# A change to a kernel

A Trainium2 kernel in raw Bass. Each change is traced through the code before it is run; then its result is given, and at the end why.

## The inputs

The reference program's inputs, by name, type and shape:

~~~text
x: float32 [4, 1024, 1024]
fside_BxSxS_0: float32 [4, 1024, 1024]
cond_512: float32 [4, 256]
L0_cond_w: float32 [1024]
L0_cond_u: float32 [1024]
L0_ffn_workspace: float32 [16, 1024]
L0_ffn_compete_w: float32 [16, 1024]
L0_ffn_compete_b: float32 [16]
L0_ffn_write_w: float32 [1024, 1024]
L0_ffn_write_b: float32 [1024]
L0_ffn_in_proj_w: float32 [3072, 1024]
L0_ffn_in_proj_b: float32 [3072]
L0_ffn_out_proj_w: float32 [1024, 1024]
L0_ffn_out_proj_b: float32 [1024]
L0_ffn_ig_w: float32 [1, 1024]
L0_ffn_ig_b: float32 [1]
L0_ffn_norm_pre_w: float32 [1024]
L0_ffn_norm_post_w: float32 [1024]
~~~

## The kernel

This version passes the check below. Parts that the changes do not touch are left out, as marked.

~~~python
import concourse.bass as bass
from concourse import mybir
from contextlib import ExitStack
fp32 = mybir.dt.float32
bf16 = mybir.dt.bfloat16
# ... lines 6 to 11 stand in the diff
S, K = 16, 4
H = C // 64
NC = C // P
NT = B * NC
BS = B * S
HS = H * S
HP = H // 2
Q = 4
TQ = T // Q
# ... lines 21 to 23 left out
BIG = 3.0e38
SCALE = 0.125
def wait(eng, sem, count):
    if not (isinstance(count, int) and count <= 0):
        eng.wait_ge(sem, count)
def exists(n):
    return not isinstance(n, int) or 0 <= n < NT
def over_tiles(eng, body, lag):
    fill = 4
    for n in range(fill):
        body(n, n % 2)
    with eng.Fori(fill // 2, NT // 2 - 1) as j:
        for p in range(2):
# ... lines 37 to 43 stand in the diff
            return ctx.enter_context(nc.sbuf_tensor(name, shape, dt))
        def sem(name):
            return ctx.enter_context(nc.semaphore(name))
        x0T_d = nc.dram_tensor("x0T_scratch", [NT, P, T], fp32).ap()
        x1T_d = nc.dram_tensor("x1T_scratch", [NT, P, C], fp32).ap()
# ... lines 49 to 59 stand in the diff
        gain = sb("gain", [P, B, NC])
# ... lines 61 to 72 stand in the diff
            return work[:, at:at + n]
        banks = [ctx.enter_context(nc.psum_tensor(f"bank{i}", [P, 2 * 512], fp32)) for i in range(4)]
        decay = sb("decay", [P, NT])
        decay2 = banks[3][:, 512:512 + NT]
        cin = sem("const_in")
        c_id = sem("const_ident")
# ... lines 79 to 81 left out
        cwraw = cut(18432, NC * S)
        cond_sems = []
        cond_ctx = ExitStack()
        def csem(name):
            cond_sems.append(cond_ctx.enter_context(nc.semaphore(name)))
            return cond_sems[-1]
# ... lines 88 to 90 left out
        rbuf = [cut(1024 * i, T) for i in (2, 3, 15)]
        def constants_sp(sp):
# ... lines 93 to 99 stand in the diff
            sp.dma_start(kbuf[1], kT[1, :, :]).then_inc(k_in[1], 16)
            for n in (1, 2):
                sp.dma_start(rbuf[n], xT[n, :, :]).then_inc(r_in[n], 16)
        def constants_pool(pool):
# ... lines 104 to 106 left out
            pool.wait_ge(c_id, 3)
            nc.gpsimd.affine_select(out=ident[:], in_=ident[:], compare_op=ALU.not_equal, fill=1.0, base=0,
# ... lines 109 to 115 stand in the diff
            def step(ins):
                n[0] += 1
                ins.then_inc(c_dve, 1)
                dve.wait_ge(c_dve, n[0])
            step(nc.vector.memset(tiny[:, 0:1], -1e-8))
# ... lines 121 to 132 stand in the diff
                                         ALU.mult))
# ... lines 134 to 142 left out
            step(nc.vector.tensor_tensor(decay2, decay[:], decay[:], ALU.mult))
# ... lines 144 to 151 stand in the diff
            act.wait_ge(c_dve, 10)
            nc.scalar.activation(small[:, 4:8], small[:, 0:4], ACT.Exp, scale=-1.0).then_inc(c_act, 1)
# ... lines 154 to 159 left out
        den = [cut(1024 * i, T) for i in (12, 13)]
        x0T = cut(14336, T)
# ... lines 162 to 168 stand in the diff
        dg_ok, ekv_ok, euv_ok = csem("diag_ok"), csem("ekv_ok"), csem("euv_ok")
        prek_ok, prev_ok, gfk_ok, gfv_ok = csem("prek_ok"), csem("prev_ok"), csem("gfk_ok"), csem("gfv_ok")
        sumk_ok, den_ok, guard_ok, l2_ok = csem("sumk_ok"), csem("den_ok"), csem("guard_ok"), csem("l2_ok")
# ... lines 172 to 180 stand in the diff
                    if n + 2 < NT:
                        wait(sp, ekv_ok, n + 1)
                        wait(sp, euv_ok, n + 1)
                        sp.dma_start(kbuf[p], kT[n + 2, :, :]).then_inc(k_in[p], 16)
# ... lines 185 to 195 stand in the diff
                nc.scalar.preload_act_table_set("natural_log_exp_and_others")
                constants_act(act)
                for i in range(NT + 3):
# ... lines 199 to 216 left out
                    if 0 <= i - 3 < NT:
                        n = i - 3
                        wait(act, nat_ok, n + 1)
                        nc.scalar.activation(xres[:, n, :, :].rearrange("p a c -> p (a c)"), ps_nat[:, :],
# ... lines 221 to 227 stand in the diff
                        wait(act, den_ok, i - 1)
# ... lines 229 to 246 left out
            def _(dve):
# ... lines 248 to 251 left out
                def forward(v, d2, done):
                    nc.vector.tensor_tensor_scan(v[:, od], d2, v[:, od], 0.0, ALU.mult, ALU.add).then_inc(done, 1)
# ... lines 254 to 259 stand in the diff
                        d = decay[:, n:n + 1]
# ... lines 261 to 285 left out
                            .then_inc(x0_ok, 1)
# ... lines 287 to 297 stand in the diff
                for i in range(NT + 2):
# ... lines 299 to 318 left out
            def _(pe):
# ... lines 320 to 324 left out
                for n in range(NT + 1):
# ... lines 326 to 352 left out
                    if n > 0:
                        c = (n - 1) % NC
# ... lines 355 to 371 stand in the diff
        kkz = cut(8192, 1024).rearrange("p (h b s) -> p h b s", h=HP, b=B)
# ... lines 373 to 375 left out
        Amat = cut(10240, 4096).rearrange("p (i h x) -> p i h x", i=2, h=HP)
# ... lines 377 to 383 stand in the diff
        sbrow, obrow = [brows[0:1, :], brows[32:33, :]], [brows[64:65, :], brows[96:97, :]]
# ... lines 385 to 404 left out
            return (k % 2, k // 2) if k < 6 else (k % 4, 0)
# ... lines 406 to 421 stand in the diff
            ss_ps, kn_ok, vn_ok, kt_ps, vt_ps = (hsem(x) for x in ("ssq_ps", "kk_nat", "vv_nat", "kkT_ps", "vvT_ps"))
            prod_ps, ev_a, ev_d, sb_ps, sb_ok = (hsem(x) for x in ("prod_ps", "ev_act", "ev_dve", "sb_ps", "sb"))
# ... lines 424 to 432 left out
            def keep_warm(ps, n):
                for _ in range(n):
                    nc.tensor.matmul(ps[:, 0:512], ident[:], xres[:, 0, 0:4, :], start=True, stop=True)
            with nc.Block() as block:
                @block.sync
                def _(sp):
                    def piece(slot, w, i):
# ... lines 440 to 445 stand in the diff
                            half = slice(CH * h, CH * h + CH)
                            sp.dma_start(obrow[h], wo_b[half].rearrange("(o c) -> o c", o=1)).then_inc(c_in, 16)
                            sp.dma_start(ws[64 * h:64 * h + 64, :], work_t[:, half]).then_inc(c_in, 16)
                        sp.dma_start(npb, npost.rearrange("(o c) -> o c", o=1).broadcast_to([P, C])).then_inc(c_in, 16)
# ... lines 450 to 456 stand in the diff
                        piece(slot, w, i)
# ... lines 458 to 481 left out
                        sp.wait_ge(st_a[i], 16 * 2)
# ... lines 483 to 517 stand in the diff
                                last = nc.tensor.matmul(
# ... lines 519 to 522 left out
                    def unfold(ps, src, done):
                        for j in range(4):
                            last = nc.tensor.transpose(ps[:, j * P:(j + 1) * P], src[:, j * P:(j + 1) * P], ident[:])
                        last.then_inc(done, 1)
                    for i in range(2):
# ... lines 528 to 533 stand in the diff
                            last = nc.tensor.matmul(psT[64 * h:64 * h + 64, 0:1], ident[:, 64 * k:64 * k + 64],
# ... lines 535 to 543 stand in the diff
                        project(psK, wsT, i, slot, kk_ps)
# ... lines 545 to 586 left out
                def copy_product(eng, copy, i):
# ... lines 588 to 596 left out
                    else:
# ... lines 598 to 606 left out
                        if held:
                            eng.wait_ge(b_out[t][slot], 32 * held)
                            copy(stageB[slot], ps[64:P, :]).then_inc(done, 1)
                @block.gpsimd
# ... lines 611 to 634 stand in the diff
                    nc.scalar.activation(hstat[:, 1:2], psT[:, 0:1], ACT.Ln, bias=tiny[:, 2:3], scale=1.0 / C)\
                        .then_inc(ln_ok, 1)
# ... lines 637 to 701 stand in the diff
                        for h in range(2):
# ... lines 703 to 715 left out
        x1s = [cut(4096 + 1024 * i, 1024) for i in (0, 1)]
# ... lines 717 to 719 left out
        x1T, lp = cut(8192, C), cut(9216, P)
# ... lines 721 to 724 left out
        def tail(t):
            first = t == 0
            junk = junks[t]
            def tsem(name):
                return stage_sem(tail_sems, f"tail_{name}")
# ... lines 730 to 733 left out
            bias_ok, mat_in = tsem("bias"), tsem("matrices_in")
            at_ps, at_ev, o_ps, y_ok, ssq_ok, ln_ok, rs_ok, x1_ok = (
                tsem(v) for v in ("attT_ps", "attT", "out_ps", "y", "ssq", "ln", "rstd", "x1"))
            saved = tsem("x1_saved")
            if first:
# ... lines 739 to 744 stand in the diff
                for k in range(4):
# ... lines 746 to 759 stand in the diff
                            wait(sp, fin, m + 1)
                            sp.dma_start(out[m, :, :], x1s[p]).then_inc(x1_out[p], 16)
# ... lines 762 to 765 left out
                    def step(b, tc, m, p):
                        if not (isinstance(m, int) and m == 0):
                            wait(sp, sc_ps, m - 1)
                            load_x(sp, t, b, tc, m, p)
                        if exists(m - 4):
                            store(m - 4, p)
                        if exists(m - 2):
# ... lines 773 to 781 stand in the diff
                                    step(b, j * 2 + p, j * 2 + (b * NC + p), p)
# ... lines 783 to 808 left out
                def _(pe):
# ... lines 810 to 820 left out
                    def body(m, p):
                        if exists(m + 1):
                            scores(m + 1, 1 - p, 0)
                        if exists(m):
                            wait(pe, att_ok, m + 1)
                            wait(pe, at_ev, m)
                            for k in range(2):
# ... lines 828 to 833 stand in the diff
# ... lines 834 to 836 left out
                            for k in range(2):
                                for h in range(2):
                                    cols = slice(512 * h, 512 * h + 512)
                                    last = nc.tensor.matmul(ps_o[:, cols], attT[:, k * P:(k + 1) * P],
                                                            Bmat[k][:, i, cols], start=(k == 0), stop=(k == 1),
                                                            skip_group_check=True)
                            last.then_inc(o_ps, 1)
# ... lines 844 to 849 stand in the diff
                                                        x1T[:, c * P:(c + 1) * P], start=(c < Q), stop=(c >= Q),
                                                        skip_group_check=True)
                            last.then_inc(l_ps, 1)
                        if first and exists(m - 1):
                            wait(pe, x1_ok, m)
                            for c in range(NC):
                                last = nc.tensor.transpose(ps_x[:, c * P:(c + 1) * P],
                                                           x1s[1 - p][:, c * P:(c + 1) * P], ident[:])
# ... lines 858 to 867 stand in the diff
# ... lines 868 to 878 left out
                    def body(m, p):
                        if exists(m):
# ... lines 881 to 887 left out
                            nc.vector.tensor_tensor(att.rearrange("p (h s) -> p h s", h=H), e3,
                                                    rcp.rearrange("p (h o) -> p h o", o=1)
                                                    .broadcast_to([P, H, S]), ALU.mult).then_inc(att_ok, 1)
                        if first and exists(m - 3):
# ... lines 892 to 899 stand in the diff
# ... lines 900 to 907 left out
                        if exists(m - 1):
                            wait(dve, rs_ok, m)
# ... lines 910 to 922 stand in the diff
# ... lines 923 to 925 left out
                    def body(m, p):
                        if exists(m):
# ... lines 928 to 933 stand in the diff
                            wait(act, ssq_ok, m)
                            nc.scalar.activation(stat[:, 1:2], stat[:, 0:1], ACT.Ln, bias=tiny[:, 2:3],
                                                 scale=1.0 / C).then_inc(ln_ok, 1)
                            wait(act, ln_ok, m)
                            nc.scalar.activation(stat[:, 2:3], stat[:, 1:2], ACT.Exp, scale=-0.5).then_inc(rs_ok, 1)
                        if exists(m + 1):
                            expo(m + 1, 1 - p)
                        if first and exists(m - 2):
                            wait(act, l_ps, m - 1)
                            nc.scalar.activation(lp, ps_l, ACT.Copy).then_inc(lp_ok, 1)
                        if first and exists(m - 1):
                            q = stat2[1 - p]
                            wait(act, x1_ok, m)
                            wait(act, l_ok, m - 2)
                            nc.scalar.activation(junk, x1s[1 - p], ACT.Square, accum_out=q[:, 0:1])\
                                .then_inc(ssq2_ok, 1)
                            wait(act, ssq2_ok, m)
                            nc.scalar.activation(q[:, 1:2], q[:, 0:1], ACT.Ln, bias=tiny[:, 2:3],
                                                 scale=1.0 / C).then_inc(ln2_ok, 1)
                            wait(act, ln2_ok, m)
                            nc.scalar.activation(q[:, 2:3], q[:, 1:2], ACT.Exp, scale=-0.5).then_inc(rs2_ok, 1)
                            wait(act, xt_ps, m)
                            wait(act, l_ps, m - 1)
                            wait(act, x1T_out, (m - 1) * 16)
                            nc.scalar.activation(x1T, ps_x[:, :], ACT.Copy).then_inc(xt_ev, 1)
# ... lines 959 to 965 stand in the diff
                        for s in head_sems.values():
                            pool.sem_clear(s)
                        def body(m, p):
# ... lines 969 to 975 stand in the diff
                        def body(m, p):
                            wait(pool, x1_ok, m + 1)
                            wait(pool, xo_in[p], (m // 2 + 1) * 16)
# ... lines 979 to 984 stand in the diff
                cond_ctx.close()
            tail(t)
def kernel(**inputs):
# ... lines 988 to 991 left out
    def cols(v, rep=1):
        return np.tile(v.reshape(-1, P).T, (1, rep))
# ... lines 994 to 998 left out
    arrays = {
# ... lines 1000 to 1004 left out
        "u_cols": cols(i["L0_cond_u"], B),
# ... lines 1006 to 1012 stand in the diff
        "wk_T": chunked(ipw[C:2 * C].T),
# ... lines 1014 to 1017 left out
        "wo_T": chunked(i["L0_ffn_out_proj_w"].T),
# ... lines 1019 to 1025 stand in the diff
        fed[f"in_{name}"] = a
# ... lines 1027 to 1031 left out
~~~

## The check

Each version is built for the chip and then run in the instruction-level simulator with its race detector on. The run must end, and the outputs must be finite and agree with the reference within bounds. A version can fail by a data race, a semaphore race, a deadlock, NaN or inf, wrong values, a read of memory that it has not written, or a refusal by the build. The simulator fills memory that was never written with NaN and refuses most reads of bytes that still belong to an earlier tile.

## Change 1, to the kernel above

~~~diff
--- before.py
+++ after.py
@@ -6,6 +6,7 @@
 ALU = mybir.AluOpType
 ACT = mybir.ActivationFunctionType
 AXX = mybir.AxisListType.X
+AXXY = mybir.AxisListType.XY
 P = 128
 B, T, C = 4, 1024, 1024
 TD = 256
@@ -37,7 +38,7 @@
             body(j * 2 + p, p)
     for n in range(NT - 2, NT + lag):
         body(n, n % 2)
-def build(nc, xT, kT, x, cond, w_cols, u_cols, work_t, cw_cols, npre_cols, cb_col, wr_T, wr_b, wq, wk_T,
+def build(nc, xT, kT, x, cond, w_cols, u_cols, work_t, cw_cols, npre_cols, npost_cols, cb_col, wr_T, wr_b, wq, wk_T,
           wv_T, bq_cols, bk_cols, bv_cols, wo_T, wo_b, npost, out):
     with ExitStack() as ctx:
         def sb(name, shape, dt=fp32):
@@ -49,11 +50,14 @@
         A_d = nc.dram_tensor("A_scratch", [B, HP, P, NC * 32], fp32).ap()
         Bm_d = nc.dram_tensor("B_scratch", [B, 2, P, C], fp32).ap()
         sb_d = nc.dram_tensor("score_bias_scratch", [B, HP, 32], fp32).ap()
+        xn_d = [nc.dram_tensor(f"x{t}_natural_scratch", [2 * B * T, C // 2], fp32).ap() for t in range(2)]
+        xn_out = [[sem("x0_natural_out")], [sem("x1_natural_out_even"), sem("x1_natural_out_odd")]]
         xres = sb("xres", [P, NT, NC, P])
         ident = sb("ident", [P, P])
         cwz = sb("cwz", [P, NC, 32])
         sumsq_w = sb("sumsq_w", [P, 32])
-        fold = sb("fold", [P, S])
+        fold = sb("fold", [P, 2, S])
+        dup = sb("dup", [P, Q, 2, S])
         rows = sb("rows", [P, P])
         ones_row, head0_row = rows[0:1, :], [rows[64:65, :], rows[96:97, :]]
         tiny = sb("tiny", [P, 4])
@@ -61,12 +65,18 @@
         ucol = sb("ucol", [P, NT])
         wcol = sb("wcol", [P, NT])
         small = sb("small", [P, 32])
-        cbcol = sb("cbcol", [BS, 1])
+        cbcol = sb("cbcol", [P, 1])
+        npostc = sb("npostc", [P, NC])
         bqc = sb("bqc", [P, HP])
         bkc = sb("bkc", [P, HP])
         bvc = sb("bvc", [P, HP])
         nprec = sb("nprec", [P, NC])
-        top8 = sb("top8", [BS, 24])
+        top8 = sb("top8", [P, 16])
+        idx8 = sb("idx8", [P, 8], mybir.dt.uint32)
+        gidx = sb("gidx", [P, K], mybir.dt.uint32)
+        base = sb("base", [P, 2])
+        lgT = sb("lgT", [P, T])
+        rstd = sb("rstd", [P, TQ])
         hstat = sb("hstat", [P, 4])
         work = sb("work", [P, 18944])
         def cut(at, n):
@@ -93,7 +103,7 @@
             sp.dma_start(kbuf[0], kT[0, :, :]).then_inc(k_in[0], 16)
             sp.dma_start(condb.rearrange("p (b d) -> p b d", b=B),
                          cond.rearrange("(o b) d -> o b d", o=1).broadcast_to([P, B, TD])).then_inc(cin, 16)
-            for dst, src in ((wcol[:], w_cols), (ucol[:], u_cols), (cwraw, cw_cols), (nprec[:], npre_cols),
+            for dst, src in ((wcol[:], w_cols), (ucol[:], u_cols), (cwraw, cw_cols), (nprec[:], npre_cols), (npostc[:], npost_cols),
                              (cbcol[:], cb_col), (bqc[:], bq_cols), (bkc[:], bk_cols), (bvc[:], bv_cols)):
                 sp.dma_start(dst, src).then_inc(cin, 16)
             sp.dma_start(rbuf[0], xT[0, :, :]).then_inc(r_in[0], 16)
@@ -109,7 +119,7 @@
                                     pattern=[[-1, P]], channel_multiplier=1).then_inc(c_id, 1)
             for q in range(Q):
                 nc.gpsimd.affine_select(out=fold[:], in_=fold[:], compare_op=ALU.not_equal, fill=1.0,
-                                        base=-32 * q, pattern=[[-1, S]], channel_multiplier=1).then_inc(c_id, 1)
+                                        base=-32 * q, pattern=[[0, 2], [-1, S]], channel_multiplier=1).then_inc(c_id, 1)
                 pool.wait_ge(c_id, 5 + q)
         def constants_dve(dve):
             n = [0]
@@ -121,12 +131,12 @@
             step(nc.vector.memset(tiny[:, 1:2], 1e-8))
             step(nc.vector.memset(tiny[:, 2:4], 1e-6))
             step(nc.vector.memset(cwz[:], 0.0))
-            step(nc.vector.memset(sumsq_w[:], 0.0))
-            step(nc.vector.memset(sumsq_w[:, S:S + 1], 1.0))
+            step(nc.vector.memset(sumsq_w[:], 1.0))
+            step(nc.vector.memset(base[0:32, 1:2], 0.25))
             step(nc.vector.memset(head0_row[0], 0.0))
             step(nc.vector.memset(head0_row[0].rearrange("o (b r) -> o b r", b=B)[:, :, 0:S], 1.0))
-            step(nc.vector.memset(top8[:, 8:16], BIG))
-            dve.wait_ge(cin, 9 * 16)
+            step(nc.vector.memset(base[32:64, 1:2], 2.0 * T + 0.25))
+            dve.wait_ge(cin, 10 * 16)
             step(nc.vector.tensor_reduce(small[:, 0:4], condb.rearrange("p (b d) -> p b d", b=B), AXX, ALU.add))
             step(nc.vector.tensor_tensor(cwz[:, :, 0:S], cwraw.rearrange("p (c s) -> p c s", c=NC),
                                          nprec[:].rearrange("p (c o) -> p c o", o=1).broadcast_to([P, NC, S]),
@@ -144,8 +154,16 @@
             step(nc.vector.tensor_copy(gain[:], g4))
             step(nc.vector.memset(head0_row[1], 0.0))
             step(nc.vector.memset(head0_row[1].rearrange("o (b r) -> o b r", b=B)[:, :, 0:S], 1.0))
+            step(nc.vector.memset(base[64:96, 1:2], 4.0 * T + 0.25))
+            step(nc.vector.memset(base[96:P, 1:2], 6.0 * T + 0.25))
+            dve.wait_ge(c_id, 4)
+            quarters = ident[:].rearrange("p (q r) -> p q r", q=Q)
+            step(nc.vector.tensor_reduce(base[:, 0:1], quarters[:, :, S:32], AXXY, ALU.add))
+            step(nc.vector.tensor_tensor(base[:, 0:1], base[:, 0:1], base[:, 1:2], ALU.add))
+            for h in range(2):
+                step(nc.vector.tensor_copy(dup[:, :, h, :], quarters[:, :, 0:S]))
         def constants_act(act):
-            act.wait_ge(cin, 9 * 16)
+            act.wait_ge(cin, 10 * 16)
             nc.scalar.activation(wcol[:], wcol[:], ACT.Exp).then_inc(c_act, 1)
             act.wait_ge(c_act, 1)
             nc.scalar.activation(wcol[:], wcol[:], ACT.Exp, scale=-1.0).then_inc(c_act, 1)
@@ -162,7 +180,7 @@
         diag = [cut(18432 + P * i, P) for i in (0, 1)]
         lgacc = cut(17408, B * TQ).rearrange("p (b t) -> p b t", b=B)
         ps_num, ps_den, ps_nat = banks[0], banks[1], banks[2]
-        ps_lg = banks[3][:, 0:TQ]
+        ps_lg, ps_ss = banks[3][:, 0:TQ], banks[3][:, TQ:2 * TQ]
         x0_out = csem("x0_out")
         kc_ok, ek_ok, eu_ok = csem("kc_ok"), csem("ek_ok"), csem("eu_ok")
         er_raw, er_ok, l1_ok = csem("er_raw"), csem("er_ok"), csem("l1_ok")
@@ -172,9 +190,16 @@
         s_ok, y_ok, euv_used, num_ok = csem("s_ok"), csem("y_ok"), csem("euv_used"), csem("num_ok")
         x0_ok, sq_ok, nat_ok, nat_ev = csem("x0_ok"), csem("sq_ok"), csem("nat_ok"), csem("nat_ev")
         lg_ok, lg_ev = csem("lg_ok"), csem("lg_ev")
+        rln_ok, rstd_ok = csem("rln_ok"), csem("rstd_ok")
         with nc.Block() as block:
             @block.sync
             def _(sp):
+                def store_natural(n):
+                    b, c = n // NC, n % NC
+                    wait(sp, nat_ev, n + 1)
+                    rows = xn_d[0].rearrange("(b u p h) c -> b h p u c", b=B, u=NC, h=2)
+                    sp.dma_start(rows[b, c // 4, :, :, c % 4 * P:c % 4 * P + P], xres[:, n, :, :])\
+                        .then_inc(xn_out[0][0], 16)
                 constants_sp(sp)
                 for n in range(NT):
                     p = n % 2
@@ -185,11 +210,15 @@
                     if n > 0 and n + 2 < NT:
                         wait(sp, s_ok, n)
                         sp.dma_start(rbuf[(n + 2) % 3], xT[n + 2, :, :]).then_inc(r_in[(n + 2) % 3], 16)
+                    if n > 1:
+                        store_natural(n - 2)
                     if n > 0:
                         wait(sp, x0_ok, n)
                         sp.dma_start(x0T_d[n - 1, :, :], x0T).then_inc(x0_out, 16)
+                store_natural(NT - 2)
                 wait(sp, x0_ok, NT)
                 sp.dma_start(x0T_d[NT - 1, :, :], x0T).then_inc(x0_out, 16)
+                store_natural(NT - 1)
                 sp.wait_ge(x0_out, 16 * NT)
             @block.scalar
             def _(act):
@@ -221,7 +250,11 @@
                                              ACT.Copy).then_inc(nat_ev, 1)
                         if n % NC == NC - 1:
                             wait(act, lg_ok, n + 1)
-                            nc.scalar.activation(lgacc[:, n // NC, :], ps_lg, ACT.Copy).then_inc(lg_ev, 1)
+                            wait(act, lg_ev, n // NC)
+                            nc.scalar.activation(rstd[:], ps_ss, ACT.Ln, bias=tiny[:, 2:3], scale=1.0 / C)\
+                                .then_inc(rln_ok, 1)
+                            wait(act, rln_ok, n // NC + 1)
+                            nc.scalar.activation(rstd[:], rstd[:], ACT.Exp, scale=-0.5).then_inc(rstd_ok, 1)
                     if i < NT:
                         wait(act, k_in[i % 2], (i // 2 + 1) * 16)
                         wait(act, euv_ok, i - 1)
@@ -254,6 +287,9 @@
                 def backward(v, d2, done):
                     back = v[:, ev][:, ::-1]
                     nc.vector.tensor_tensor_scan(back, d2, back, 0.0, ALU.mult, ALU.add).then_inc(done, 1)
+                def logits(b):
+                    wait(dve, rstd_ok, b + 1)
+                    nc.vector.tensor_tensor(lgacc[:, b, :], ps_lg, rstd[:], ALU.mult).then_inc(lg_ev, 1)
                 for n in range(NT + 1):
                     p = n % 2
                     if n < NT:
@@ -287,11 +323,14 @@
                     if n < NT:
                         wait(dve, prev_ok, 2 * n + 2)
                         backward(gfv, d2, gfv_ok)
+                        if n > NC and n % NC == 1:
+                            logits(n // NC - 1)
                         forward(gfv, d2, gfv_ok)
                         wait(dve, sumk_ok, n + 1)
                         wait(dve, lg_ok, n - 1)
                         nc.vector.scalar_tensor_tensor(den[p], eu[p], EXP_CAP, ps_den[:, :], ALU.min, ALU.add)\
                             .then_inc(den_ok, 1)
+                logits(B - 1)
             @block.gpsimd
             def _(pool):
                 constants_pool(pool)
@@ -355,17 +394,15 @@
                         wait(pe, sq_ok, n)
                         if c == 0:
                             wait(pe, lg_ev, (n - 1) // NC)
-                        for w, v, k in ((cwz[:, c, :], x0T, 0), (sumsq_w[:], den[1 - p], 1)):
+                        for ps, w, v in ((ps_lg, cwz[:, c, :], x0T), (ps_ss, sumsq_w[:], den[1 - p])):
                             for q in range(Q):
-                                last = nc.tensor.matmul(ps_lg[32 * q:32 * q + 32, :], w, v[:, q * TQ:(q + 1) * TQ],
-                                                        start=(c == 0 and k == 0), stop=(c == NC - 1 and k == 1),
-                                                        skip_group_check=True)
+                                last = nc.tensor.matmul(ps[32 * q:32 * q + 32, :], w, v[:, q * TQ:(q + 1) * TQ],
+                                                        start=(c == 0), stop=(c == NC - 1), skip_group_check=True)
                         last.then_inc(lg_ok, 1)
         CH = C // 2
         ring = [cut(at, 4096).rearrange("p (a c) -> p a c", a=4) for at in (0, 4096, 10240)]
-        lgT, repl, ew = cut(10240, 1032), cut(11272, 1032), cut(12304, T)
-        WTz = cut(8192, 1024).rearrange("p (t b s) -> p t b s", t=NC, b=B)
-        Xb = cut(9216, C)
+        rowsG = [cut(8192 + CH * k, CH) for k in range(K)]
+        Xb = cut(16384, CH)
         XbT = cut(14336, NC * BS).rearrange("p (c s) -> p c s", c=NC)
         wbb, tsum = cut(14848, CH), cut(15360, CH)
         nat = [cut(14336, CH), cut(14848, CH)]
@@ -377,7 +414,6 @@
         Bmat = [cut(at, 2048).rearrange("p (i x) -> p i x", i=2) for at in (14336, 0)]
         sbias = sb("sbias", [P, 2, HS])
         bias_in = [sem("score_bias_in_0"), sem("score_bias_in_1")]
-        lognat = cut(16384, NC * BS).rearrange("p (t x) -> p t x", t=NC)
         wsT = cut(16384, NC * BS).rearrange("p (c x) -> p c x", c=NC)
         ws, npb = cut(16896, CH), cut(17920, C)
         brows = cut(17408, CH)
@@ -406,16 +442,13 @@
         def head(t):
             def hsem(name):
                 return stage_sem(head_sems, f"head_{name}")
-            c_in, st_s = hsem("rows_in"), hsem("bias_out")
+            c_in, st_s = hsem("constants_in"), hsem("bias_out")
             w_in = [hsem(f"weights_in_{i}") for i in range(3)]
             wo_in = [hsem(f"wo_in_{i}") for i in range(4)]
             st_a = [hsem(f"A_out_{i}") for i in range(4)]
-            if t == 0:
-                lgt_ps, nat_rstd, nat_ln, lognat_ok = (
-                    hsem(x) for x in ("lgt_ps", "nat_rstd", "nat_ln", "lognat_ok"))
-            lgT_ps, lgT_ok, dtop, sel_ok, repl_ok = (hsem(x) for x in ("lgT_ps", "lgT_ok", "top", "sel", "repl"))
-            e4_ok, e_ok, mask_ok, w_ok, wt_ps = (hsem(x) for x in ("e4", "e", "mask", "W", "WT_ps"))
-            wtz0, wtz_ok, xb_ps, xb_a, xb_d = (hsem(x) for x in ("WTz0", "WTz", "Xb_ps", "Xb_act", "Xb_dve"))
+            lgt_ps, lgT_ok, dtop, sel_ok, idx_ok = (hsem(x) for x in ("lgt_ps", "lgT", "top", "sel", "index"))
+            g_in = [hsem(f"rows_in_{k}") for k in range(K)]
+            e4_ok, w4_ok, xb_ok = (hsem(x) for x in ("e4", "w4", "Xb"))
             xbt_ps, xbt_ok, wr_ps, t1_ok, t2_ok = (hsem(x) for x in ("XbT_ps", "XbT", "write_ps", "t1", "t2"))
             ssq_ok, ln_ok, rs_ok, ws_ok, wst_ps = (hsem(x) for x in ("ssq", "ln", "rstd", "ws", "wsT_ps"))
             wsT_ok, kk_ps, kz, kk_ok, vv_ps, vv_ok = (hsem(x) for x in ("wsT", "kk_ps", "kkz0", "kk", "vv_ps", "vv"))
@@ -440,6 +473,7 @@
                         sp.dma_start(ring[slot], w[:, 4 * i:4 * i + 4, :]).then_inc(w_in[slot], 16)
                     piece(0, wr_T, 0)
                     piece(1, wr_T, 1)
+                    piece(2, wk_T, 0)
                     if t == 0:
                         sp.wait_ge(lgt_ps, 1)
                         for h in range(2):
@@ -450,7 +484,7 @@
                     for h in range(2):
                         sp.dma_start(wbb[64 * h:64 * h + 64, :], wr_b[CH * h:CH * h + CH]
                                      .rearrange("(o c) -> o c", o=1).broadcast_to([BS, CH])).then_inc(c_in, 16)
-                    for slot, w, i, free, count in ((2, wk_T, 0, wt_ps, 1), (0, wk_T, 1, wr_ps, 1),
+                    for slot, w, i, free, count in ((0, wk_T, 1, wr_ps, 1),
                                                     (1, wv_T, 0, wr_ps, 2), (2, wv_T, 1, kk_ps, 1),
                                                     (0, wq, 0, kk_ps, 2), (1, wq, 1, vv_ps, 1)):
                         sp.wait_ge(free, count)
@@ -483,35 +517,18 @@
                 @block.tensor
                 def _(pe):
                     if t == 0:
-                        for i in range(2 * B):
-                            last = nc.tensor.transpose(psA[:, i * P:(i + 1) * P],
-                                                       lgacc[:, i // 2, (i % 2) * P:(i % 2 + 1) * P], ident[:])
+                        for b in range(B):
+                            for q in range(Q):
+                                last = nc.tensor.matmul(psB[32 * b:32 * b + 32, q * TQ:(q + 1) * TQ],
+                                                        dup[:, q, :, :], lgacc[:, b, :], start=True, stop=True,
+                                                        skip_group_check=True)
                         last.then_inc(lgt_ps, 1)
-                        pe.wait_ge(lognat_ok, B)
-                    for c in range(NC):
-                        last = nc.tensor.transpose(psB[0:BS, c * P:(c + 1) * P], lognat[:, c, :], ident[:])
-                    last.then_inc(lgT_ps, 1)
-                    keep_warm(psX, 5)
-                    pe.wait_ge(w_ok, 1)
-                    for c in range(NC):
-                        last = nc.tensor.transpose(psC[:, c * BS:(c + 1) * BS], ew[0:BS, c * P:(c + 1) * P],
-                                                   ident[0:BS, 0:BS])
-                    last.then_inc(wt_ps, 1)
-                    pe.wait_ge(wtz_ok, 1)
-                    for c in range(NC):
-                        for h in range(2):
-                            for b in range(B):
-                                last = nc.tensor.matmul(
-                                    psX[32 * b:32 * b + 32, 512 * h:512 * h + 512], WTz[:, c, b, :],
-                                    xres[:, b * NC + 4 * h:b * NC + 4 * h + 4, c, :],
-                                    start=(c == 0), stop=(c == NC - 1), skip_group_check=True)
-                    last.then_inc(xb_ps, 1)
-                    pe.wait_ge(xb_a, 1)
-                    pe.wait_ge(xb_d, 1)
-                    for c in range(NC):
-                        last = nc.tensor.transpose(psA[:, c * P:(c + 1) * P], Xb[:, c * P:(c + 1) * P], ident[:])
+                    keep_warm(psX, 8)
+                    pe.wait_ge(xb_ok, K)
+                    for j in range(4):
+                        last = nc.tensor.transpose(psA[:, j * P:(j + 1) * P], Xb[:, j * P:(j + 1) * P], ident[:])
                     last.then_inc(xbt_ps, 1)
-                    pe.wait_ge(xbt_ok, 1)
+                    pe.wait_ge(xbt_ok, 2)
                     def project(ps, xT, i, slot, done):
                         for c in range(4 * i, 4 * i + 4):
                             for q in range(Q):
@@ -528,6 +545,8 @@
                         pe.wait_ge(w_in[i], 16)
                         project(psW, XbT, i, i, wr_ps)
                     keep_warm(psX, 1)
+                    pe.wait_ge(t2_ok, 1)
+                    unfold(psC, tsum, wst_ps)
                     pe.wait_ge(ssq_ok, 1)
                     for h in range(2):
                         for k in range(2):
@@ -535,9 +554,6 @@
                                                     hstat[:, 0:1], start=(k == 0), stop=(k == 1),
                                                     skip_group_check=True)
                     last.then_inc(ss_ps, 1)
-                    keep_warm(psX, 1)
-                    pe.wait_ge(ws_ok, 2)
-                    unfold(psC, ws, wst_ps)
                     pe.wait_ge(wsT_ok, 1)
                     for i, slot, loads in ((0, 2, 1), (1, 0, 2)):
                         pe.wait_ge(w_in[slot], 16 * loads)
@@ -611,24 +627,22 @@
                 def _(pool):
                     for s in cond_sems if t == 0 else tail_sems.values():
                         pool.sem_clear(s)
+                    pool.wait_ge(idx_ok, 1)
+                    for done in xn_out[t]:
+                        pool.wait_ge(done, 16 * NT // len(xn_out[t]))
+                    for k in range(K):
+                        pool.indirect_dma_start(out=rowsG[k], out_offset=None, in_=xn_d[t],
+                                                in_offset=bass.IndirectOffsetOnAxis(ap=gidx[:, k:k + 1], axis=0))\
+                            .then_inc(g_in[k], 16)
                 @block.scalar
                 def _(act):
                     nc.scalar.preload_act_table_set("natural_log_exp_and_others")
                     if t == 0:
                         act.wait_ge(lgt_ps, 1)
-                        ss = psA[:, :].rearrange("p (g q r) -> p g q r", g=2 * B, q=Q)[:, :, :, S]
-                        sm = small[:].rearrange("p (g q) -> p g q", g=2 * B)
-                        nc.scalar.activation(sm, ss, ACT.Ln, bias=tiny[:, 2:3], scale=1.0 / C).then_inc(nat_ln, 1)
-                        act.wait_ge(nat_ln, 1)
-                        nc.scalar.activation(small[:], small[:], ACT.Exp, scale=-0.5).then_inc(nat_rstd, 1)
-                    act.wait_ge(lgT_ps, 1)
-                    nc.scalar.activation(lgT[0:BS, 0:T], psB[0:BS, :], ACT.Identity, bias=cbcol[:]).then_inc(lgT_ok, 1)
-                    act.wait_ge(sel_ok, 2)
-                    nc.scalar.activation(top8[:, 16:20], top8[:, 0:4], ACT.Exp, bias=top8[:, 20:21],
-                                         accum_out=top8[:, 21:22]).then_inc(e4_ok, 1)
-                    nc.scalar.activation(ew[0:BS, :], lgT[0:BS, 0:T], ACT.Exp, bias=top8[:, 20:21]).then_inc(e_ok, 1)
-                    act.wait_ge(xb_ps, 1)
-                    nc.scalar.activation(Xb[:, 0:512], psX[:, 0:512], ACT.Copy).then_inc(xb_a, 1)
+                        nc.scalar.activation(lgT[:], psB[:, :], ACT.Identity, bias=cbcol[:]).then_inc(lgT_ok, 1)
+                    act.wait_ge(sel_ok, 1)
+                    nc.scalar.activation(top8[:, 8:12], top8[:, 0:4], ACT.Exp, bias=top8[:, 12:13],
+                                         accum_out=top8[:, 13:14]).then_inc(e4_ok, 1)
                     act.wait_ge(t2_ok, 1)
                     nc.scalar.activation(nat[0], tsum, ACT.Square, accum_out=hstat[:, 0:1]).then_inc(ssq_ok, 1)
                     act.wait_ge(ss_ps, 1)
@@ -637,65 +651,60 @@
                     act.wait_ge(ln_ok, 1)
                     nc.scalar.activation(hstat[:, 2:3], hstat[:, 1:2], ACT.Exp, scale=-0.5).then_inc(rs_ok, 1)
                     act.wait_ge(kk_ps, 2)
-                    nc.scalar.activation(nat[0], psK, ACT.Copy).then_inc(kn_ok, 1)
+                    act.wait_ge(rs_ok, 1)
+                    nc.scalar.activation(nat[0], psK, ACT.Copy, scale=hstat[:, 2:3]).then_inc(kn_ok, 1)
                     act.wait_ge(vv_ps, 2)
-                    nc.scalar.activation(nat[1], psC, ACT.Copy).then_inc(vn_ok, 1)
+                    nc.scalar.activation(nat[1], psC, ACT.Copy, scale=hstat[:, 2:3]).then_inc(vn_ok, 1)
                     for i in range(0, 16, 2):
                         copy_product(act, lambda o, x: nc.scalar.activation(o, x, ACT.Copy), i)
                 @block.vector
                 def _(dve):
-                    nc.vector.memset(WTz, 0.0).then_inc(wtz0, 1)
-                    nc.vector.memset(lgT[0:BS, T:T + 4], BIG).then_inc(wtz0, 1)
                     if t == 0:
-                        dve.wait_ge(nat_rstd, 1)
-                        for b in range(B):
-                            src = psA[:, b * 256:(b + 1) * 256].rearrange("p (h q r) -> p h q r", h=2, q=Q)
-                            rst = small[:, b * 8:(b + 1) * 8].rearrange("p (h q o) -> p h q o", h=2, o=1)
-                            dst = lognat[:, :, b * S:(b + 1) * S].rearrange("p (q h) s -> p h q s", h=2)
-                            nc.vector.tensor_tensor(dst, src[:, :, :, 0:S], rst.broadcast_to([P, 2, Q, S]),
-                                                    ALU.mult).then_inc(lognat_ok, 1)
-                    dve.wait_ge(lgT_ok, 1)
-                    nc.vector.max(top8[:, 0:8], lgT[0:BS, 0:T]).then_inc(dtop, 1)
+                        dve.wait_ge(lgT_ok, 1)
+                    nc.vector.max(top8[:, 0:8], lgT[:]).then_inc(dtop, 1)
                     dve.wait_ge(dtop, 1)
-                    nc.vector.tensor_copy(top8[:, 8:12], top8[:, 0:4]).then_inc(sel_ok, 1)
-                    nc.vector.tensor_scalar(top8[:, 20:21], top8[:, 0:1], -1.0, None, ALU.mult).then_inc(sel_ok, 1)
-                    dve.wait_ge(sel_ok, 1)
-                    dve.wait_ge(wtz0, 2)
-                    nc.vector.match_replace(repl[0:BS, 0:T + 4], top8[:, 8:16], lgT[0:BS, 0:T + 4], -BIG)\
-                        .then_inc(repl_ok, 1)
-                    dve.wait_ge(repl_ok, 1)
-                    nc.vector.tensor_tensor(repl[0:BS, 0:T], repl[0:BS, 0:T], lgT[0:BS, 0:T], ALU.not_equal)\
-                        .then_inc(mask_ok, 1)
+                    nc.vector.tensor_scalar(top8[:, 12:13], top8[:, 0:1], -1.0, None, ALU.mult).then_inc(sel_ok, 1)
+                    nc.vector.max_index(idx8[:], top8[:, 0:8], lgT[:]).then_inc(dtop, 1)
+                    dve.wait_ge(dtop, 2)
+                    nc.vector.tensor_scalar(gidx[:], idx8[:, 0:K], 2.0, base[:, 0:1], ALU.mult, ALU.add)\
+                        .then_inc(idx_ok, 1)
                     dve.wait_ge(e4_ok, 1)
-                    nc.vector.reciprocal(top8[:, 22:23], top8[:, 21:22]).then_inc(mask_ok, 1)
-                    dve.wait_ge(mask_ok, 2)
-                    dve.wait_ge(e_ok, 1)
-                    nc.vector.scalar_tensor_tensor(ew[0:BS, :], repl[0:BS, 0:T], top8[:, 22:23], ew[0:BS, :],
-                                                   ALU.mult, ALU.mult).then_inc(w_ok, 1)
-                    dve.wait_ge(wt_ps, 1)
-                    nc.vector.tensor_copy(WTz[:, :, :, 0:S], psC.rearrange("p (t b s) -> p t b s", t=NC, b=B))\
-                        .then_inc(wtz_ok, 1)
+                    nc.vector.reciprocal(top8[:, 14:15], top8[:, 13:14]).then_inc(w4_ok, 1)
+                    dve.wait_ge(w4_ok, 1)
+                    nc.vector.tensor_scalar(top8[:, 8:12], top8[:, 8:12], top8[:, 14:15], None, ALU.mult)\
+                        .then_inc(w4_ok, 1)
                     dve.wait_ge(c_in, 16 * (7 if t == 0 else 2))
                     nc.vector.tensor_tensor(wbb, wbb, ws, ALU.add).then_inc(t1_ok, 1)
-                    dve.wait_ge(xb_ps, 1)
-                    nc.vector.tensor_copy(Xb[:, 512:1024], psX[:, 512:1024]).then_inc(xb_d, 1)
+                    dve.wait_ge(w4_ok, 2)
+                    dve.wait_ge(g_in[0], 16)
+                    nc.vector.tensor_scalar(Xb, rowsG[0], top8[:, 8:9], None, ALU.mult).then_inc(xb_ok, 1)
+                    for k in range(1, K):
+                        dve.wait_ge(g_in[k], 16)
+                        dve.wait_ge(xb_ok, k)
+                        nc.vector.scalar_tensor_tensor(Xb, rowsG[k], top8[:, 8 + k:9 + k], Xb, ALU.mult, ALU.add)\
+                            .then_inc(xb_ok, 1)
                     dve.wait_ge(xbt_ps, 1)
-                    nc.vector.tensor_copy(XbT.rearrange("p c (b s) -> p c b s", b=B),
-                                          psA[:, :].rearrange("p (c b r) -> p c b r", c=NC, b=B)[:, :, :, 0:S])\
-                        .then_inc(xbt_ok, 1)
+                    for h in range(2):
+                        nc.vector.tensor_copy(
+                            XbT[:, 4 * h:4 * h + 4, :].rearrange("p j (b s) -> p j b s", b=B),
+                            psA[:, 0:512].rearrange("p (j b h s) -> p j b h s", j=4, b=B, h=2)[:, :, :, h, :])\
+                            .then_inc(xbt_ok, 1)
+                    dve.wait_ge(xb_ok, K)
                     nc.vector.memset(cut(8192, 2048), 0.0).then_inc(kz, 1)
                     dve.wait_ge(wr_ps, 2)
                     dve.wait_ge(t1_ok, 1)
                     nc.vector.tensor_tensor(tsum, psW, wbb, ALU.add).then_inc(t2_ok, 1)
+                    dve.wait_ge(wst_ps, 1)
+                    nc.vector.tensor_tensor(wsT.rearrange("p (h j) x -> p j h x", h=2),
+                                            psC.rearrange("p (j h x) -> p j h x", j=4, h=2),
+                                            npostc[:].rearrange("p (h j o) -> p j h o", h=2, o=1)
+                                            .broadcast_to([P, 4, 2, BS]), ALU.mult).then_inc(wsT_ok, 1)
                     dve.wait_ge(rs_ok, 1)
                     for h in range(2):
                         rows = slice(64 * h, 64 * h + 64)
                         nc.vector.scalar_tensor_tensor(ws[rows, :], tsum[rows, :], hstat[rows, 2:3],
                                                        npb[rows, CH * h:CH * h + CH], ALU.mult, ALU.mult)\
                             .then_inc(ws_ok, 1)
-                    dve.wait_ge(wst_ps, 1)
-                    nc.vector.tensor_copy(wsT.rearrange("p (h j) x -> p j h x", h=2),
-                                          psC.rearrange("p (j h x) -> p j h x", j=4, h=2)).then_inc(wsT_ok, 1)
                     dve.wait_ge(kz, 1)
                     for ps, z, bias, have, done in ((psT, kkz, bkc, kt_ps, kk_ok), (psW, vvz, bvc, vt_ps, vv_ok)):
                         dve.wait_ge(have, 1)
@@ -739,6 +748,7 @@
                 x1T_out, xt_ps, xt_ev, ssq2_ok, ln2_ok, rs2_ok, l_ps, lp_ok, l2_ps, l_ok = (
                     tsem(v) for v in ("x1T_out", "x1T_ps", "x1T", "ssq2", "ln2", "rstd2", "l_ps", "lp",
                                       "l2_ps", "logits"))
+                lt_ps, lt_ev = tsem("lt_ps"), tsem("lt")
             else:
                 fin = tsem("final")
             def wait_Bm(eng):
@@ -746,14 +756,23 @@
                     eng.wait_ge(b_out[t][k], 32 * (3, 3, 1, 1)[k])
             ps_s = [banks[0][:, 0:256], banks[0][:, 512:768]]
             ps_at, ps_l = banks[1][:, 0:256], banks[1][:, 512:640]
-            ps_l2 = banks[1][:, 640:656]
+            ps_l2, ps_lt = banks[1][:, 640:672], banks[1][:, 768:768 + P]
             ps_o, ps_x = banks[2], banks[3]
             rcp, mxp = (den16[:], mx[:]) if first else (banks[3][:, 512:528], banks[3][:, 528:544])
+            def tiles(eng, body, lag):
+                if first:
+                    for n in range(NT + lag):
+                        body(n, n % 2)
+                else:
+                    over_tiles(eng, body, lag)
             with nc.Block() as block:
                 @block.sync
                 def _(sp):
                     def store(m, p):
                         if first:
+                            wait(sp, x1_ok, m + 1)
+                            sp.dma_start(xn_d[1].rearrange("(m p h) c -> m p (h c)", m=NT, h=2)[m, :, :], x1s[p])\
+                                .then_inc(xn_out[1][p], 16)
                             wait(sp, xt_ev, m + 1)
                             sp.dma_start(x1T_d[m, :, :], x1T).then_inc(x1T_out, 16)
                         else:
@@ -773,9 +792,9 @@
                             load_residual(m - 2, p)
                     wait_Bm(sp)
                     for b in range(B):
-                        if b == 0:
+                        if b == 0 or first:
                             for tc in range(4):
-                                step(0, tc, tc, tc % 2)
+                                step(b, tc, b * NC + tc, tc % 2)
                         else:
                             with sp.Fori(0, 2) as j:
                                 for p in range(2):
@@ -828,6 +847,12 @@
                                 last = nc.tensor.transpose(ps_at[:, k * P:(k + 1) * P], att[:, k * P:(k + 1) * P],
                                                            ident[:])
                             last.then_inc(at_ps, 1)
+                        if first and exists(m - 3):
+                            b = (m - 3) // NC
+                            wait(pe, l_ok, m - 2)
+                            wait(pe, lt_ev, m - 3)
+                            nc.tensor.matmul(ps_lt[32 * b:32 * b + 32, :], ldup[1 - p][:], ident[:], start=True,
+                                             stop=True, skip_group_check=True).then_inc(lt_ps, 1)
                         if exists(m + 1):
                             scores(m + 1, 1 - p, 1)
                         if exists(m):
@@ -844,6 +869,7 @@
                         if first and exists(m - 2):
                             wait(pe, xt_ev, m - 1)
                             wait(pe, l_ok, m - 2)
+                            wait(pe, lt_ev, m - 2)
                             for c in range(NC):
                                 q = c % Q
                                 last = nc.tensor.matmul(ps_l[32 * q:32 * q + 32, :], cwz[:, c, :],
@@ -858,10 +884,10 @@
                             last.then_inc(xt_ps, 1)
                         if first and exists(m - 2):
                             wait(pe, lp_ok, m - 1)
-                            nc.tensor.matmul(ps_l2, lp, fold[:], start=True, stop=True).then_inc(l2_ps, 1)
+                            nc.tensor.matmul(ps_l2, lp, fold[:].rearrange("p h s -> p (h s)"), start=True, stop=True).then_inc(l2_ps, 1)
                     scores(0, 0, 0)
                     scores(0, 0, 1)
-                    over_tiles(pe, body, 2 if first else 0)
+                    tiles(pe, body, 3 if first else 0)
                 @block.vector
                 def _(dve):
                     def submax(m, p):
@@ -892,8 +918,8 @@
                             n = m - 3
                             wait(dve, l2_ps, m - 2)
                             wait(dve, rs2_ok, m - 2)
-                            nc.vector.tensor_scalar(lognat[:, n % NC, bass.ds(n // NC * S, S)], ps_l2,
-                                                    stat2[1 - p][:, 2:3],
+                            wait(dve, lt_ps, n - 1)
+                            nc.vector.tensor_scalar(ldup[1 - p][:], ps_l2, stat2[1 - p][:, 2:3],
                                                     None, ALU.mult).then_inc(l_ok, 1)
                         if exists(m - 1):
                             n = m - 1
@@ -910,13 +936,14 @@
                             if not first:
                                 wait(dve, x1_out[1 - p], (m - 1) // 2 * 16)
                             else:
+                                wait(dve, xn_out[1][1 - p], (m - 1) // 2 * 16)
                                 wait(dve, saved, m - 2)
                                 wait(dve, xt_ps, m - 2)
                                 wait(dve, ssq2_ok, m - 2)
                             nc.vector.scalar_tensor_tensor(x1s[1 - p], y, stat[:, 2:3], npb, ALU.mult, ALU.mult)\
                                 .then_inc(x1_ok, 1)
                     submax(0, 0)
-                    over_tiles(dve, body, 3 if first else 1)
+                    tiles(dve, body, 3 if first else 1)
                 @block.scalar
                 def _(act):
                     nc.scalar.preload_act_table_set("natural_log_exp_and_others")
@@ -928,6 +955,11 @@
                             wait(act, at_ps, m + 1)
                             wait(act, o_ps, m)
                             nc.scalar.activation(attT, ps_at, ACT.Copy).then_inc(at_ev, 1)
+                        if first and exists(m - 3):
+                            rows, tc = slice((m - 3) // NC * 32, (m - 3) // NC * 32 + 32), (m - 3) % NC
+                            wait(act, lt_ps, m - 2)
+                            nc.scalar.activation(lgT[rows, tc * P:(tc + 1) * P], ps_lt[rows, :], ACT.Identity,
+                                                 bias=cbcol[rows, :]).then_inc(lt_ev, 1)
                         if exists(m - 1):
                             wait(act, y_ok, m)
                             nc.scalar.activation(junk, y, ACT.Square, accum_out=stat[:, 0:1]).then_inc(ssq_ok, 1)
@@ -959,7 +991,7 @@
                     expo(0, 0)
                     if first:
                         wait_Bm(act)
-                    over_tiles(act, body, 2 if first else 1)
+                    tiles(act, body, 3 if first else 1)
                 if first:
                     @block.gpsimd
                     def _(pool):
@@ -969,7 +1001,7 @@
                             wait(pool, x1_ok, m + 1)
                             nc.gpsimd.tensor_copy(xres[:, bass.ds(m // NC * NC, NC), m % NC, :],
                                                   x1s[p].rearrange("p (c x) -> p c x", c=NC)).then_inc(saved, 1)
-                        over_tiles(pool, body, 0)
+                        tiles(pool, body, 0)
                 else:
                     @block.gpsimd
                     def _(pool):
@@ -979,6 +1011,7 @@
                             nc.gpsimd.tensor_tensor(x1s[p], x1s[p], xo[p], ALU.add).then_inc(fin, 1)
                         over_tiles(pool, body, 0)
         stat2 = [sb("stat_even", [P, 4]), sb("stat_odd", [P, 4])]
+        ldup = [sb("ldup_even", [P, 2 * S]), sb("ldup_odd", [P, 2 * S])]
         for t in range(2):
             head(t)
             if t == 0:
@@ -1006,7 +1039,8 @@
         "workspace": np.tile(i["L0_ffn_workspace"], (B, 1)),
         "cw_cols": chunked(i["L0_ffn_compete_w"].T).reshape(P, NC * S),
         "npre_cols": cols(i["L0_ffn_norm_pre_w"]),
-        "cb_col": np.tile(i["L0_ffn_compete_b"], B).reshape(BS, 1),
+        "npost_cols": cols(i["L0_ffn_norm_post_w"]),
+        "cb_col": np.tile(i["L0_ffn_compete_b"], 2 * B).reshape(P, 1),
         "wr_T": chunked(i["L0_ffn_write_w"].T),
         "wr_b": i["L0_ffn_write_b"],
         "wq": chunked(ipw[:C]),
@@ -1019,7 +1053,7 @@
         "wo_b": i["L0_ffn_out_proj_b"],
         "npost": i["L0_ffn_norm_post_w"],
     }
-    nc = bacc.Bacc("TRN2", target_bir_lowering=False, num_devices=1)
+    nc = bacc.Bacc("TRN2", target_bir_lowering=False, num_devices=1, dynamic_dma_scratch_size=8192)
     fed, args = {}, []
     for name, a in arrays.items():
         a = np.ascontiguousarray(a)
~~~

### Trace

1. Hunks in order.
- Constants: `fold` becomes [P,2,S]. `dup`, `base`, `idx8`, `gidx`, `lgT`, `rstd`, `npostc`, `xn_d` and `xn_out` are new, and one more `cin` load makes the wait 10*16.
- `sumsq_w` becomes all ones.
- Stage 1: `ps_ss = banks[3][:, TQ:2*TQ]` is split off from `ps_lg`. ACT computes `rstd` from it and DVE's `logits(b)` multiplies. SP gains `store_natural`.
- PE's logit matmuls now form two groups with `start=(c == 0)`.
- Head: logits are spread by `dup` into `psB`. `max`, `max_index`, `gidx` and four indirect gathers into `rowsG` replace the mask path. `wsT` is scaled by `npostc`, and rstd moves to the K/V copies.
- Tail: x1 rows are stored to `xn_d[1]`, `ldup` goes through `ps_lt` to `lgT`, and `first` is fully unrolled.
- Host: `npost_cols`, a wider `cb_col`, and DMA scratch of 8192.

2. Constants. Do the DVE step counts shift before `act.wait_ge(c_dve, 10)`? Up to `cin`, steps are swapped one for one: `sumsq_w` twice becomes `sumsq_w` plus `base[0:32]`, and `top8` becomes `base[32:64]`. The count holds.
`base[:, 0:1]` sums `quarters[:, :, S:32]`, which is 1 where p%32 >= 16, so it is h. The four quadrant memsets add 0, 2T, 4T and 6T, plus 0.25. All of these are single-stepped through `dve.wait_ge(c_dve, n[0])`, and `ident` is waited for with `c_id` 4.

3. `store_natural`. The row is ((b*8+u)*128+p)*2+h, and `xres[p, n, u, :]` is token u*128+p of chunk c. h is c//4 and the column is (c%4)*128, so `2*idx + 2T*b + h` names the same row. Can SP deadlock? At loop n=2 it waits `nat_ev` 1, which ACT produces at i=3 before its `den_ok` wait. The kbuf and rbuf loads of loop n were issued earlier. At n=31 it wants `nat_ev` 30, from i=32. Nothing printed makes that depend on a later SP line. The gather waits for 16*32 = 512 on `xn_out[0][0]`, the full total, so several DMAs sharing that semaphore are harmless.

4. The `rstd` handshake. ACT at i=10 (n=7) waits `lg_ok` 8, then Ln, then `rln_ok` 1, Exp, `rstd_ok`. DVE at n=9 runs `logits(0)` behind `rstd_ok` 1, and PE at its n=9 (c=0) waits `lg_ev` 1. ACT's reads of the bank therefore precede DVE's, and both precede PE's next writes. The last batch is covered by `logits(B - 1)`. No collision is found here.

5. The accumulation itself. TQ = 256, so `ps_lg` is columns 0:256 and `ps_ss` 256:512 of `banks[3]`: 2048 bytes, one PSUM bank. Each q writes the same quadrant 32q:32q+32 for both. Do the two groups disturb each other? The PSUM page of the Trainium skill says that a first matmul with the start flag clears the written-bits of the whole 2 KiB bank over the quadrants written, not only its own columns.
By hand for b=0, quadrant 0:
- c=0, `ps_lg`, start=True: bits cleared, columns 0:256 written and set.
- c=0, `ps_ss`, start=True: bits of all 512 columns cleared, columns 256:512 written and set. Columns 0:256 keep data with clear bits.
- c=1, `ps_lg`, start=False: bits clear, so it overwrites. Chunk 0's product is lost. The bits are now set.
- c=1, `ps_ss`: bits set, adds.
- c=2..7: both add.

At c=7 `ps_lg` holds chunks 1 to 7 and `ps_ss` all eight.

6. Does the old form excuse this? The removed line had `start=(c == 0 and k == 0)`, one start for one group on one region. The new `start=(c == 0)` fires for both regions. `skip_group_check=True` is still there, so the group check is skipped. PE runs its matmuls in program order, so the loss happens on every schedule, in all four quadrants and all four batches.

7. Consequence. `logits(b)` multiplies a sum lacking 128 of 1024 channels by the correct `rstd`. `lgT` gets finite but wrong logits. `max` and `max_index` then choose different tokens and `top8` different softmax weights, so `Xb`, the workspace, K, V and x1 change. Indices remain in 0..1023, hence gather rows remain in 0..8191; no out-of-range access or NaN follows.

8. Remaining head places. `rowsG` occupies 8192:10240, and the zeroing of that range waits `xb_ok` K. `Xb` at 16384 shares bytes with `wsT`, but the `wsT` write waits `wst_ps`, after PE's transposes of `Xb`. `piece(2, wk_T, 0)` loads 10240:14336, disjoint from `rowsG` and from `lgacc` at 17408. The four `psB` start matmuls do not accumulate, so their bit clearing costs nothing. K and V copies wait `rs_ok`, directly or by ACT order.

9. Tail. `ps_l`, `ps_l2` and `ps_lt` share the second half of `banks[1]`. `ps_l`'s eight matmuls are consecutive, so no other start falls between c<Q and c>=Q. PE waits `lt_ev` m-2 before `ps_l` and `l_ok` m-2 before `ps_lt`, so the new ACT and DVE reads are closed. For `x1s[1-p]`, tile 2 waits 16 on `xn_out[1][0]`, the store of tile 0. `ldup` for tile n waits `lt_ps` n-1, which covers tile n-2's read.

10. Space, from printed large items: `xres` 131072, `work` 75776, `lgT` 4096, `sbias` 2048, `rstd` 1024, `cwz` 1024, and `ident`, `rows`, `dup` 512 each: 216576 bytes. Against 229376 - 8192 = 221184 this leaves 4608 for small tiles. Some declarations are left out, so the exact total cannot be formed; the printed small tiles total well below that.

11. Weighing. The bit clearing of step 5 is certain and raises no error; no race, cycle or illegal operand was found ahead of it. The forecast is finite outputs that disagree with the reference, because stage-0 selection uses logits without channel chunk 0. The residual doubt is whether the bounds are loose enough to absorb a different token choice, or whether the space of step 10 fails at the build.

Verdict before the run: it gives wrong values (chance of passing: 5 in 100).

### Result

The version failed with a semaphore race.

~~~text
SemaphoreRace: Pool (I-8178) drains, which waits for semaphore $174 head_rows_in_0 to reach 32, the software DGE's count for the DMAs it queued on it, but the semaphore is at 16 after being decremented or cleared without a dma_reset: on hardware Pool is still waiting (dma_reset the semaphore before clearing it).
~~~

## Trying a fix

Pool's drain waits for 32 on `head_rows_in_0`, the software DGE's running count, and finds 16. `head` takes `g_in` from `hsem`, so the name goes into `head_sems`; both stages likely share one semaphore. The gather of stage 0 adds 16, `tail(0)` runs `pool.sem_clear(s)` over `head_sems.values()`, and the gather of stage 1 adds 16 again: queued 32, present 16. The `g_in` line set this off, for all four k. A repair must keep the semaphore level with the queue's count. Four semaphores outside `head_sems`, never cleared, do so with waits of 16 * (t + 1), and need no reset. Step 5's separate fault is mended as well: one zero matmul per quadrant starts the whole shared bank, and both sums then only accumulate.

~~~diff
--- before.py
+++ after.py
@@ -395,8 +395,11 @@
                         if c == 0:
                             wait(pe, lg_ev, (n - 1) // NC)
+                            for q in range(Q):
+                                nc.tensor.matmul(banks[3][32 * q:32 * q + 32, 0:512], cwz[:, 0:2, S:32],
+                                                 x0T[:, 0:512], start=True, stop=False, skip_group_check=True)
                         for ps, w, v in ((ps_lg, cwz[:, c, :], x0T), (ps_ss, sumsq_w[:], den[1 - p])):
                             for q in range(Q):
                                 last = nc.tensor.matmul(ps[32 * q:32 * q + 32, :], w, v[:, q * TQ:(q + 1) * TQ],
-                                                        start=(c == 0), stop=(c == NC - 1), skip_group_check=True)
+                                                        start=False, stop=(c == NC - 1), skip_group_check=True)
                         last.then_inc(lg_ok, 1)
         CH = C // 2
@@ -415,4 +418,5 @@
         sbias = sb("sbias", [P, 2, HS])
         bias_in = [sem("score_bias_in_0"), sem("score_bias_in_1")]
+        g_in = [sem(f"gather_in_{k}") for k in range(K)]
         wsT = cut(16384, NC * BS).rearrange("p (c x) -> p c x", c=NC)
         ws, npb = cut(16896, CH), cut(17920, C)
@@ -448,5 +452,4 @@
             st_a = [hsem(f"A_out_{i}") for i in range(4)]
             lgt_ps, lgT_ok, dtop, sel_ok, idx_ok = (hsem(x) for x in ("lgt_ps", "lgT", "top", "sel", "index"))
-            g_in = [hsem(f"rows_in_{k}") for k in range(K)]
             e4_ok, w4_ok, xb_ok = (hsem(x) for x in ("e4", "w4", "Xb"))
             xbt_ps, xbt_ok, wr_ps, t1_ok, t2_ok = (hsem(x) for x in ("XbT_ps", "XbT", "write_ps", "t1", "t2"))
@@ -677,8 +680,8 @@
                     nc.vector.tensor_tensor(wbb, wbb, ws, ALU.add).then_inc(t1_ok, 1)
                     dve.wait_ge(w4_ok, 2)
-                    dve.wait_ge(g_in[0], 16)
+                    dve.wait_ge(g_in[0], 16 * (t + 1))
                     nc.vector.tensor_scalar(Xb, rowsG[0], top8[:, 8:9], None, ALU.mult).then_inc(xb_ok, 1)
                     for k in range(1, K):
-                        dve.wait_ge(g_in[k], 16)
+                        dve.wait_ge(g_in[k], 16 * (t + 1))
                         dve.wait_ge(xb_ok, k)
                         nc.vector.scalar_tensor_tensor(Xb, rowsG[k], top8[:, 8 + k:9 + k], Xb, ALU.mult, ALU.add)\
~~~

The count and the semaphores now both reach 16 in stage 0 and 32 in stage 1, so the drain ends, and DVE's second wait cannot pass on the first gather's 16. The number of semaphores stays the same. The zero weights `cwz[:, 0:2, S:32]` write 512 columns, one bank, so no later start clears a sum's bits. A fault in the second stage that the message hid, or loose agreement with the reference, remains possible, but a pass is likelier. Chance of passing: 77 in 100.

The patched version was refused by the build.

~~~text
AssertionError: matmul: the stationary operand (lhsT) lowers to [[256, 128], [32, 2], [1, 16]], which must be a [K, M] pattern with exactly one free dimension (got 3 dims including the partition dim); slice or rearrange lhsT so its free dims merge (the compiler back end: "RHS AP can only have one free dimension")
  line 1066, in kernel: build(nc, *args)
  line 357, in build: @block.tensor
  line 398, in _: nc.tensor.matmul(banks[3][32 * q:32 * q + 32, 0:512], cwz[:, 0:2, S:32],
~~~

### A second try, on top of the first

The run shows nothing yet of the semaphore repair: the build stopped earlier, at the zero matmul that the first try added for step 5, so that part of the patch was faulty. The message names its stationary operand: `cwz[:, 0:2, S:32]` lowers to [[256, 128], [32, 2], [1, 16]]. The two free dims are 16 columns out of each block of 32, so they cannot merge, and the build wants exactly one. `dup[:, q, :, :]` is accepted because its free dims are contiguous. `cwz` has no run of 32 zero columns. The repair here supplies one: a tensor `zero_w` of [P, 32], zeroed by a step late in `constants_dve`, which likely precedes DVE's tile loop and so every `x0_ok`. The gather semaphores stay as patched.

~~~diff
--- before.py
+++ after.py
@@ -57,4 +57,5 @@
         cwz = sb("cwz", [P, NC, 32])
         sumsq_w = sb("sumsq_w", [P, 32])
+        zero_w = sb("zero_w", [P, 32])
         fold = sb("fold", [P, 2, S])
         dup = sb("dup", [P, Q, 2, S])
@@ -157,4 +158,5 @@
             step(nc.vector.memset(base[64:96, 1:2], 4.0 * T + 0.25))
             step(nc.vector.memset(base[96:P, 1:2], 6.0 * T + 0.25))
+            step(nc.vector.memset(zero_w[:], 0.0))
             dve.wait_ge(c_id, 4)
             quarters = ident[:].rearrange("p (q r) -> p q r", q=Q)
@@ -396,5 +398,5 @@
                             wait(pe, lg_ev, (n - 1) // NC)
                             for q in range(Q):
-                                nc.tensor.matmul(banks[3][32 * q:32 * q + 32, 0:512], cwz[:, 0:2, S:32],
+                                nc.tensor.matmul(banks[3][32 * q:32 * q + 32, 0:512], zero_w[:],
                                                  x0T[:, 0:512], start=True, stop=False, skip_group_check=True)
                         for ps, w, v in ((ps_lg, cwz[:, c, :], x0T), (ps_ss, sumsq_w[:], den[1 - p])):
~~~

`zero_w[:]` has a single free dim of 32, so the build's rule is met. The extra DVE step comes after the ten that ACT counts, and it is waited for before the next step. Its 128 bytes per partition fit, since the first version with the change already built and step 10 left room. The semaphore repair is then tested for the first time; a fault behind it in the second stage or in the values is the main risk. Chance of passing: 77 in 100.

The patched version passed the check.

The run confirms that the semaphore repair and the bank start hold together, though not on a chip; no run tested either alone, so the need for the zero matmuls is not shown. The semaphore part cures the fault and adds no wait. `zero_w` costs 128 bytes per partition and PE sixteen more matmuls. That `hsem` shares semaphores, that `constants_dve` precedes the tile loop and that the `sq_ok` which PE waits for comes after `x0_ok` are readings of left-out lines.

## Why change 1 failed

The deciding rule comes from the message: a semaphore on which Pool has queued DMAs, and on which it queues more after a clear as here, needs, as the message puts it, a `dma_reset` before it is cleared, because the clear leaves the software DGE's count standing. By the message, Pool would still be waiting on hardware, so a chip would hang.

Before the change, Pool's printed head block held only `sem_clear` calls, and the head's printed DMAs were issued by `sp`, so the tail's clear met no such count.

The trace in hindsight. Step 8 is where the miss lies. It visited `rowsG`, `Xb` and the ring, but never asked what later happens to the new gather semaphores. Step 3 counted `xn_out` for the same gather and stopped there. The assumption was that an `hsem` may carry a Pool DMA as safely as the others. The question to ask was which loops clear `head_sems` between the two calls of `head(t)`. Step 11's "no race" therefore rested on an unmade check.

Steps 5 and 6 hold against the PSUM page. The wrong values forecast in step 7 were not shown by any run: the reported failure is the semaphore's, and the passing run had both repairs. Step 8 also miscounts: the loops over `b` and `q` make sixteen `psB` start matmuls, not four, though its conclusion stands, since none of them accumulates.

To carry over. When a change adds DMAs queued by Pool, follow their completion semaphore through every clear, decrement and reuse: by this checker's message, clearing or decrementing it without a `dma_reset` leaves the software DGE's count ahead of the semaphore.
